# A change to a kernel

A Trainium2 kernel in raw Bass. Each change is traced through the code before it is run; then its result is given, and at the end why.

## The inputs

From the reference program:

~~~python
kernel_name = 'mk_macaron_d1_jaxref_r4_01f609'
_drawn_inputs = setup_inputs
def setup_inputs(seed: int=0):
    np.random.seed(seed)
    _w = jnp.asarray
    def _L0_attn_setup():
        import jax, jax.numpy as jnp
        import numpy as np
        HEAD_NUM = 16
        NEG_BIG = 1000000.0
        key = jax.random.key(seed)
        ks = jax.random.split(key, 5)
        E = 256
        B, S = (1, 1024)
        x = jax.random.normal(ks[0], (B, S, E), dtype=jnp.float32)
        W1 = jax.random.normal(ks[1], (E, 3 * E), dtype=jnp.float32) * (1.0 / np.sqrt(E))
        b1 = jax.random.normal(ks[2], (3 * E,), dtype=jnp.float32) * 0.02
        Wp = jax.random.normal(ks[3], (E, E), dtype=jnp.float32) * (1.0 / np.sqrt(E))
        bp = jax.random.normal(ks[4], (E,), dtype=jnp.float32) * 0.02
        return {'x': x, 'W1': W1, 'b1': b1, 'Wp': Wp, 'bp': bp}
    _L0_attn_in = _L0_attn_setup()
    def _L0_ffn_setup():
        import jax, jax.numpy as jnp
        import numpy as np
        NUM_EXPERTS = 8
        EXPERT_CAPACITY = 2.0
        key = jax.random.key(seed)
        k1, k2, k3, k4 = jax.random.split(key, 4)
        B, T, C, H, E = (4, 1024, 256, 1024, NUM_EXPERTS)
        x = jax.random.normal(k1, (B, T, C), jnp.float32)
        gate_w = jax.random.normal(k2, (C, E), jnp.float32) * 0.02
        w1 = jax.random.normal(k3, (E, C, H), jnp.float32) * 0.02
        w2 = jax.random.normal(k4, (E, H, C), jnp.float32) * 0.02
        return {'x': x, 'gate_w': gate_w, 'w1': w1, 'w2': w2}
    _L0_ffn_in = _L0_ffn_setup()
    _d = {'L0_attn_x': _L0_attn_in['x'], 'L0_attn_W1': _L0_attn_in['W1'], 'L0_attn_b1': _L0_attn_in['b1'], 'L0_attn_Wp': _L0_attn_in['Wp'], 'L0_attn_bp': _L0_attn_in['bp'], 'L0_ffn_gate_w': _L0_ffn_in['gate_w'], 'L0_ffn_w1': _L0_ffn_in['w1'], 'L0_ffn_w2': _L0_ffn_in['w2']}
    _x0 = _d['L0_attn_x']
    _d['L0_attn_x'] = jax.random.normal(jax.random.fold_in(jax.random.key(seed), 1), (4, 1024, 256), dtype=_x0.dtype)
    del _x0
    return _d
def setup_inputs(seed=0):
    import zlib
    import numpy as np
    out = dict(_drawn_inputs(seed))
    spreads = {}
    factors = {'L0_attn_bp': 2.937}
    for name, (base, spread) in spreads.items():
        noise = np.random.default_rng([zlib.crc32(name.encode()), seed]).standard_normal(out[name].shape)
        drawn = base * np.exp(spread * noise) if base else spread * noise
        out[name] = jnp.asarray(drawn.astype(out[name].dtype))
    for name, factor in factors.items():
        out[name] = (out[name] * factor).astype(out[name].dtype)
    return out
~~~

## The kernel

This version passes the check below. Parts that the changes do not touch are left out, as marked.

~~~python
from contextlib import ExitStack
import concourse.bass as bass
from concourse import mybir
ALU = mybir.AluOpType
ACT = mybir.ActivationFunctionType
AX = mybir.AxisListType
F32 = mybir.dt.float32
F32R = mybir.dt.float32r
BF16 = mybir.dt.bfloat16
F16 = mybir.dt.float16
I32 = mybir.dt.int32
U32 = mybir.dt.uint32
P = 128
PAD = 32
BANK = 512
# ... lines 16 to 19 left out
class Shapes:
    def __init__(self, x, gate_w, w1):
        self.B, self.T, self.C = x.shape
        self.E = gate_w.shape[1]
        self.H = w1.shape[2]
        self.CAP = 2 * self.T // self.E
        self.TT = self.T // P
        self.KC = self.C // P
        self.J = self.H // P
        self.BE = self.B * self.E
        self.ROW = self.C + self.E
        self.SH = self.CAP // P
        self.ST = self.B * self.SH
        self.U = 2 * self.E
        self.Q = self.ST // 2
        assert self.CAP == 2 * P and self.KC == 2 and self.ST == 8 and self.TT == 8 and self.E == 8
class Ring:
    def __init__(self, sem, depth):
        self.sem, self.depth = sem, depth
    def start(self, eng):
        eng.sem_inc(self.sem, self.depth)
    def wait_free(self, eng, k):
        eng.wait_ge(self.sem, k + 1)
    def emptied(self, ins):
        ins.then_inc(self.sem, 1)
    def wait_emptied(self, eng, k):
        eng.wait_ge(self.sem, k + 1 + self.depth)
class Chain:
    def __init__(self, eng, sem, base=0):
        self.eng, self.sem, self.base, self.n = eng, sem, base, 0
    def did(self, ins):
        ins.then_inc(self.sem, 1)
        self.n += 1
    def settle(self):
        self.eng.wait_ge(self.sem, self.base + self.n)
    def pause(self):
        self.settle()
        self.eng.sem_inc(self.sem, 1)
        self.n += 1
class Moments:
    DVE_STEPS = 3
    def __init__(self, s, sb, sem, tag):
        self.s = s
        self.stats = sb(f"stats{tag}", [P, s.TT, 6], F32)
        self.mv = sb(f"mean_var{tag}", [P, s.TT, 2], F32)
        self.ve = sb(f"var_eps{tag}", [P, s.TT], F32)
        self.rstd = sb(f"rstd{tag}", [P, s.TT], F32)
        self.dve = sem(f"norm_dve{tag}")
        self.var_ready = sem(f"var_ready{tag}")
# ... lines 69 to 78 stand in the diff
        self.ex = sb(f"ex{tag}", [P, s.TT, s.E], F32)
        self.tot = sb(f"tot{tag}", [P, s.TT], F32)
        self.inv = sb(f"inv{tag}", [P, s.TT], F32)
        self.wide = sb(f"wide{tag}", [P, 2 * P], F32)
        self.row_ready = sem(f"row_ready{tag}")
        self.turned = sem(f"turned{tag}")
        self.turn_ring = Ring(sem(f"turn_free{tag}"), turn.shape[1] if turn is not None else 1)
        own = lambda name, shared: sem(f"{name}{tag}") if like is None else shared
        self.wide_ready = own("wide_ready", like and like.wide_ready)
        self.wide_copied = own("wide_copied", like and like.wide_copied)
        self.score_ready = own("score_ready", like and like.score_ready)
        self.sub_ready = own("sub_ready", like and like.sub_ready)
        self.ex_ready = sem(f"ex_ready{tag}")
        self.prob_ready = sem(f"prob_ready{tag}")
        self.table_out = sem(f"table_out{tag}")
def gate_stats(g, dve, chain, x):
    s = g.s
    for t in range(s.TT):
        last = dve.bn_stats(g.stats[:, t, :], x[:, t, :])
    chain.did(last)
    chain.pause()
    for t in range(s.TT):
        last = dve.bn_aggr(g.mv[:, t, :], g.stats[:, t, :])
    chain.did(last)
    chain.settle()
    dve.tensor_scalar(g.ve[:], g.mv[:, :, 1], LN_EPS, None, ALU.add).then_inc(g.var_ready, 1)
def gate_rstd(g, pool, b, power):
    pool.wait_ge(g.var_ready, b + 1)
    pool.tensor_tensor(g.rstd[:], g.ve[:], power[:], ALU.pow).then_inc(g.rstd_ready, 1)
def gate_rows(g, dve, b, x):
    s = g.s
    dve.wait_ge(g.rstd_ready, b + 1)
    dve.wait_ge(g.table_out, 16 * (b + 1))
    for t in range(s.TT):
        last = dve.tensor_scalar(g.row[:, t, 0:s.C], x[:, t, :], g.mv[:, t, 0:1], g.rstd[:, t:t + 1],
                                 ALU.subtract, ALU.mult)
    last.then_inc(g.row_ready, 1)
def gate_turn(g, pe, n, ident):
# ... lines 117 to 119 left out
    for t in range(4):
        last = pe.transpose(g.turn[:, n % g.turn_ring.depth, t * P:(t + 1) * P],
                            g.row[:, 4 * half + t, c * P:(c + 1) * P], ident[:])
# ... lines 123 to 133 left out
def gate_score_turn(g, pe, nth, score, ident):
    pe.wait_ge(g.wide_copied, nth + 1)
    for n in range(2):
        last = pe.transpose(score[:, n * P:(n + 1) * P], g.wide[:, n * P:(n + 1) * P], ident[:])
    return last
def by_tile(g, score):
    return score.rearrange("p (n q e) -> p q n e", n=2, q=4)[:, :, :, 0:g.s.E]
def gate_copy(g, act, n):
    c, half = n // 2, n % 2
    act.wait_ge(g.turned, n + 1)
    g.turn_ring.emptied(act.activation(g.xT[:, c, half * BANK:(half + 1) * BANK],
                                       g.turn[:, n % g.turn_ring.depth, :], ACT.Copy))
def gate_exp(g, act, b):
    act.wait_ge(g.sub_ready, b + 1)
    act.activation(g.ex[:], g.sub[:], ACT.Exp).then_inc(g.ex_ready, 1)
def gate_softmax_front(g, dve, chain, score):
    s = g.s
    split = lambda v: v.rearrange("p (q n) -> p q n", n=2)
    chain.did(dve.tensor_reduce(split(g.top[:]), by_tile(g, score), AX.X, ALU.max))
    chain.settle()
    return dve.tensor_tensor(g.sub[:].rearrange("p (q n) e -> p q n e", n=2), by_tile(g, score),
                             split(g.top[:]).unsqueeze(3).to_broadcast([P, 4, 2, s.E]), ALU.subtract)
def gate_softmax_back(g, dve, chain, nth, prob, b):
    s = g.s
    dve.wait_ge(g.ex_ready, nth + 1)
    chain.did(dve.tensor_reduce(g.tot[:], g.ex[:], AX.X, ALU.add))
    chain.settle()
    chain.did(dve.reciprocal(g.inv[:], g.tot[:]))
    chain.settle()
    chain.did(dve.tensor_tensor(g.row[:, :, s.C:s.ROW], g.ex[:],
                                g.inv[:].unsqueeze(2).to_broadcast([P, s.TT, s.E]), ALU.mult))
    chain.settle()
    dve.tensor_copy(prob[:, ds(b * s.TT * s.E, s.TT * s.E)].rearrange("p (t e) -> p t e", t=s.TT),
                    g.row[:, :, s.C:s.ROW]).then_inc(g.prob_ready, 1)
def gate_table(g, sp, nth, table, b):
    s = g.s
    sp.wait_ge(g.prob_ready, nth + 1)
    dst = table.rearrange("(b t p) r -> b p t r", b=s.B, p=P)[b]
    sp.dma_start(dst, g.row[:]).then_inc(g.table_out, 16)
def gate_start(g, eng):
    eng.sem_inc(g.table_out, 16)
    g.turn_ring.start(eng)
def norm_block(nc, s, c, x, table, acc, prob):
# ... lines 177 to 187 stand in the diff
        pairs = [gates[b:b + 2] for b in range(0, s.B, 2)]
        block = ctx.enter_context(nc.Block())
        @block.sync
        def _(sp):
            for b, g in batches:
                gate_start(g, sp)
# ... lines 194 to 204 stand in the diff
            for b, g in batches:
                gate_rstd(g, pool, 0, c.power)
            make_more_constants(nc, c, s, pool)
        @block.tensor
        def _(pe):
            pe.wait_ge(c.first_made, 2)
            pe.wait_ge(c.gate_in, 16)
            for pair in pairs:
                for n in range(4):
                    for g in pair:
                        gate_turn(g, pe, n, c.ident)
            for b, g in batches:
                g.turn_ring.wait_emptied(pe, 3)
                gate_score(g, pe, c.gate, g.turn[:, 0, 0:2 * P])
            for b, g in batches:
                gate_score_turn(g, pe, b, g.score[:], c.ident).then_inc(g.score_ready, 1)
        @block.scalar
        def _(act):
            for pair in pairs:
                for n in range(4):
                    for g in pair:
                        gate_copy(g, act, n)
            for b, g in batches:
                gate_exp(g, act, b)
        @block.vector
        def _(dve):
            chains = [Chain(dve, g.dve) for g in gates]
            for b, g in batches:
                dve.wait_ge(x_loaded[b], 16)
                gate_stats(g, dve, chains[b], xin[b])
                if b:
                    gate_rows(gates[b - 1], dve, 0, xin[b - 1])
            gate_rows(gates[-1], dve, 0, xin[-1])
            dve.wait_ge(c.made, c.MADE)
            convert_constants(nc, c, dve)
            for b, g in batches:
                gate_score_copy(g, dve, b, g.turn[:, 0, 0:2 * P])
            for b, g in batches:
                dve.wait_ge(g.score_ready, b + 1)
# ... lines 244 to 249 stand in the diff
        self.sem = lambda n: ctx.enter_context(nc.semaphore(n))
        self.gate_w = gate_w
        self.gate = sb("gate", [P, s.KC, PAD], F32)
        self.ident = sb("ident", [P, P], F32)
        self.identb = sb("identb", [P, P], BF16)
        self.ones = sb("ones", [P, P], BF16)
        self.upto = sb("upto", [P, P], BF16)
        self.later = sb("later", [P, P], BF16)
        self.slot = sb("slot", [P, s.CAP], F16)
        self.tok = sb("tok", [P, s.TT], F16)
        self.first = sb("first", [P, s.B, s.SH], F32)
        self.digit_i = sb("digit_i", [P, DIGITS + 2, 3], I32)
        self.digit_f = sb("digit_f", [P, DIGITS + 2], F32)
        self.power = sb("power", [P, s.TT], F32)
        self.blank = self.sem("blank")
        self.made = self.sem("made")
        self.first_made = self.sem("first_made")
        self.gate_blank = self.sem("gate_blank")
        self.gate_in = self.sem("gate_in")
        self.converted = self.sem("converted")
        self.acc_init = self.sem("acc_init")
    MADE = 8
    def patterns(self, s, sb):
        self.slot_i = sb("slot_i", [P, s.CAP], I32)
        self.tok_i = sb("tok_i", [P, s.TT], I32)
        self.first_i = sb("first_i", [P, s.B, s.SH], I32)
        self.shift = sb("shift", [P, DIGITS + 2, 3], I32)
        self.value = sb("value", [P, DIGITS + 2, 3], I32)
def make_constants(nc, c, s, pool):
    pool.memset(c.gate[:], 0.0).then_inc(c.gate_blank, 1)
# ... lines 280 to 285 left out
def make_more_constants(nc, c, s, pool):
# ... lines 287 to 302 left out
    pool.iota(c.first_i[:], pattern=[[s.T, s.B], [0, s.SH]], base=0, channel_multiplier=0).then_inc(c.made, 1)
# ... lines 304 to 310 left out
class Route:
    def __init__(self, nc, s, c, sb, sem, count, run, lists, prob, index):
        self.nc, self.s, self.c, self.prob, self.index = nc, s, c, prob, index
        B, E, TT, BE = s.B, s.E, s.TT, s.BE
        self.thr = sb("thr", [P, BE], I32)
        self.base = sb("base", [P, 3, BE], I32)
        self.trial = sb("trial", [P, 3, BE], I32)
        self.kept = sb("kept", [P, 3, BE], F32)
        self.add = sb("add", [P, BE], I32)
        self.tries = sb("tries", [P, 3, B, TT, E], BF16)
        self.over = sb("over", [P, B, TT, E], BF16)
        self.equal = sb("equal", [P, B, TT, E], BF16)
        self.need = sb("need", [P, BE], F32)
        self.fits = sb("fits", [P, B, TT, E], BF16)
        self.taken = sb("taken", [P, B, TT, E], BF16)
        self.rank = sb("rank", [P, E, B, TT], F32)
        self.hot = sb("hot", [P, 2, TT, s.CAP], F16)
        self.count, self.run, self.lists = count, run, lists
        self.dve, self.tried, self.counted = sem("route_dve"), sem("tried"), sem("counted")
        self.hot_ready, self.listed, self.index_ready = sem("hot_ready"), sem("listed"), sem("index_ready")
def route_search(r, dve):
    s, c = r.s, r.c
    B, TT, E = s.B, s.TT, s.E
    pv = r.prob[:].rearrange("p (b t e) -> p b t e", b=B, t=TT)
    def spread(v):
        return v.rearrange("p (b e) -> p b e", b=B).unsqueeze(2).to_broadcast([P, B, TT, E])
# ... lines 337 to 379 left out
    chain.did(dve.tensor_tensor(r.fits[:], r.run.rearrange("p t (b e) -> p b t e", b=B), spread(r.need[:]), ALU.is_le))
# ... lines 381 to 385 left out
    chain.did(dve.tensor_tensor(r.rank[:].rearrange("p e b t -> p b t e"),
                                r.run.rearrange("p t (b e) -> p b t e", b=B), r.fits[:], ALU.mult))
# ... lines 388 to 401 left out
        for n in (TOGETHER * i + k for k in range(TOGETHER)):
            for m in range(3):
                pe.wait_ge(r.tried, 3 * n + m + 1)
                last = totals(r.count[:, m, :], lambda t: r.tries[:, m, :, t, :])
            last.then_inc(r.counted, 1)
    pe.wait_ge(r.tried, 3 * (DIGITS + 1) + 1)
    totals(r.count[:, 0, :], lambda t: r.over[:, :, t, :])
    running(r.equal).then_inc(r.counted, 1)
    pe.wait_ge(r.tried, 3 * (DIGITS + 1) + 2)
    running(r.fits).then_inc(r.counted, 1)
def route_hot(r, dve, u, first, last):
    s = r.s
    for n in range(first, last):
        ins = dve.tensor_scalar(r.hot[:, n // s.TT, n % s.TT, :], r.c.slot[:],
                                r.rank[:].rearrange("p e b t -> p (e b t)")[:, ds(2 * s.TT * u + n, 1)], None, ALU.is_equal)
    if last == 2 * s.TT:
        ins.then_inc(r.hot_ready, 1)
def route_list(r, pe, u, first=False):
    s = r.s
    if not first:
        pe.wait_ge(r.index_ready, u)
    pe.wait_ge(r.hot_ready, u + 1)
    for b in range(2):
        for h in range(s.SH):
            for t in range(s.TT):
                last = pe.matmul(r.lists[:, b * s.SH + h:b * s.SH + h + 1], r.hot[:, b, t, h * P:(h + 1) * P],
                                 r.c.tok[:, t:t + 1], start=(t == 0), stop=(t == s.TT - 1))
    last.then_inc(r.listed, 1)
def route_index(r, dve, u, half):
    s = r.s
# ... lines 432 to 438 stand in the diff
    FIRST, LOOP = 2, 4
    LOOPS = (U - 2 * FIRST) // LOOP
    TURN_AT = 5
    HOT = 4
    with ExitStack() as ctx:
# ... lines 444 to 449 stand in the diff
        w2_hi, w2_lo = (sb(n, [P, 2, J, C], F32R) for n in ("w2_hi", "w2_lo"))
# ... lines 451 to 457 stand in the diff
        turn = ps("turn", [P, KC, BANK])
        up = ps("up", [P, 2, BANK])
        down = ps("down", [P, 2, BANK])
        chosen = ps("chosen", [P, BANK])
        r = Route(nc, s, c, sb, sem, turn[:, 0, 0:3 * s.BE].rearrange("p (m k) -> p m k", m=3),
                  up[:, 0, 0:s.TT * s.BE].rearrange("p (t k) -> p t k", t=s.TT),
                  chosen[:, 0:Q], prob, index)
        w1_loaded, w2_loaded = sem("w1_loaded"), sem("w2_loaded")
        w1_hi_ready, w1_ready = sem("w1_hi_ready"), sem("w1_ready")
        w2_hi_ready, w2_ready = sem("w2_hi_ready"), sem("w2_ready")
        list_ready, pool_steps = sem("list_ready"), sem("pool_steps")
        gathered = [sem(f"gathered{k}") for k in range(2)]
        added = [sem(f"added{k}") for k in range(2)]
        turned, xs_hi_ready, gained = sem("turned"), sem("xs_hi_ready"), sem("gained")
        up_done, h_hi_ready, down_done = sem("up_done"), sem("h_hi_ready"), sem("down_done")
        turn_ring = Ring(sem("xs_ready"), KC)
        up_ring = Ring(sem("gelu_done"), 2)
        act_ring = Ring(sem("h_ready"), 2)
        down_ring = Ring(sem("y_ready"), 2)
        def dma_total(u, k):
            return 8 * Q * (u - k % 2) + 16 * Q
        def added_total(u, k):
            return dma_total(u, k) + 16 * Q
        def splits(u, k):
            return (J // 2) * (u - k % 2) + J
        def expert(u, k):
            return u // 2 if isinstance(u, int) else (u - k % 2) // 2
        def piece(weights_in, hi, lo, k, j):
            flat = lambda v: v.rearrange("p a b -> p (a b)")[:, j * WP:(j + 1) * WP]
            return flat(weights_in[:]), flat(hi[:, k]), flat(lo[:, k])
# ... lines 488 to 495 left out
        def hold(pool, sem, value):
            pool.wait_ge(sem, value)
            pool.sem_inc(pool_steps, 1)
# ... lines 499 to 504 left out
        block = ctx.enter_context(nc.Block())
        @block.sync
        def _(sp):
            w1_v = w1.rearrange("e (k p) h -> e p k h", p=P)
            w2_v = w2.rearrange("e (j p) n -> e p j n", p=P)
            sp.dma_start(w1_in[:], w1_v[0]).then_inc(w1_loaded, 16)
            sp.dma_start(w2_in[:], w2_v[0]).then_inc(w2_loaded, 16)
            with sp.Fori(0, s.E - 1) as e:
                sp.wait_ge(w1_ready, J * (e + 1))
                sp.dma_start(w1_in[:], w1_v[e + 1]).then_inc(w1_loaded, 16)
                sp.wait_ge(w2_ready, J * (e + 1))
                sp.dma_start(w2_in[:], w2_v[e + 1]).then_inc(w2_loaded, 16)
        @block.gpsimd
        def _(pool):
            down_ring.start(pool)
            act_ring.start(pool)
            up_ring.start(pool)
            turn_ring.start(pool)
            def gather(u, k, reused=True):
                if at_least(u, 2):
                    pool.wait_ge(added[k % 2], added_total(u - 4, k))
                if at_least(u, 2):
                    pool.sem_inc(pool_steps, 1)
                pool.wait_ge(r.index_ready, u + 1)
                pool.tensor_copy(lists[:, k % 4, :], index[:, ds(u * Q, Q)]).then_inc(list_ready, 1)
                if reused:
                    pool.wait_ge(turned, KC * (u - 1))
                    pool.wait_ge(gained, u - 1)
                hold(pool, list_ready, u + 1)
                for q in range(Q):
                    pool.indirect_dma_start(rows[:, k % 2, q, :], None, table,
                                            bass.IndirectOffsetOnAxis(lists[:, k % 4, q:q + 1], 0)
                                            ).then_inc(gathered[k % 2], 16)
            def add(u, k):
                pool.wait_ge(added[k % 2], added_total(u - 2, k))
                for q in range(Q):
                    hold(pool, down_ring.sem, Q * u + q + 1 + down_ring.depth)
                    pool.indirect_dma_start(acc, bass.IndirectOffsetOnAxis(lists[:, k % 4, q:q + 1], 0),
                                            y[:, k % 2, q, :], None, compute_op=ALU.add
                                            ).then_inc(added[k % 2], 16)
            def body(u, k):
                if at_least(u, 1):
# ... lines 547 to 556 stand in the diff
                pool.wait_ge(added[k], added_total(U - 2 + k, k))
        @block.tensor
        def _(pe):
            def turn_rows(u, k):
                pe.wait_ge(gathered[k % 2], dma_total(u, k))
                for kc in range(KC):
                    turn_ring.wait_free(pe, KC * u + kc)
                    for q in range(Q):
                        last = pe.transpose(turn[:, kc, q * P:(q + 1) * P],
                                            rows[:, k % 2, q, kc * P:(kc + 1) * P], c.ident[:])
                    last.then_inc(turned, 1)
            def multiply_up(u, k, j):
                b, eb = k % 2, k // 2
                if j == 0:
                    turn_ring.wait_emptied(pe, KC * u + KC - 1)
                    pe.wait_ge(w1_ready, splits(u, k))
                up_ring.wait_free(pe, J * u + j)
                terms = [(w, x, kc) for kc in range(KC)
                         for w, x in ((w1_hi, xT_hi), (w1_hi, xT_lo), (w1_lo, xT_hi))]
                for n, (w, x, kc) in enumerate(terms):
                    last = pe.matmul(up[:, j % 2, :], w[:, eb, kc, j * P:(j + 1) * P], x[:, b, kc, :],
                                     start=(n == 0), stop=(n == len(terms) - 1))
                last.then_inc(up_done, 1)
            def multiply_down(u, k, step):
                b, eb = k % 2, k // 2
                q, part = step // 2, step % 2
                if step == 0:
                    act_ring.wait_emptied(pe, J * u + J - 1)
                    pe.wait_ge(w2_ready, splits(u, k))
                if part == 0:
                    down_ring.wait_free(pe, Q * u + q)
                terms = [(h, w, j) for j in range(J)
                         for h, w in ((h_hi, w2_hi), (h_hi, w2_lo), (h_lo, w2_hi))]
                half = len(terms) // 2
                for n in range(part * half, (part + 1) * half):
                    h, w, j = terms[n]
                    last = pe.matmul(down[:, q % 2, 0:C], h[:, b, j, q * P:(q + 1) * P], w[:, eb, j, :],
# ... lines 594 to 596 left out
            def body(u, k):
                for j in range(J):
# ... lines 599 to 603 left out
                    if j == J - 2 and before(u, U - 2):
# ... lines 605 to 610 left out
            for step in range(2 * Q):
                multiply_down(U - 1, (U - 1) % LOOP, step)
        @block.scalar
        def _(act):
            def rows_hi(u, k, reused=True):
                if reused:
                    act.wait_ge(up_done, J * (u - 1))
                for kc in range(KC):
                    act.wait_ge(turned, KC * u + kc + 1)
                    act.activation(xT_hi[:, k % 2, kc, :], turn[:, kc, :], ACT.Copy).then_inc(xs_hi_ready, 1)
# ... lines 621 to 628 left out
            def body(u, k):
                for j in range(J):
                    act.wait_ge(up_done, J * u + j + 1)
                    act_ring.wait_free(act, J * u + j)
                    up_ring.emptied(act.activation(act_f[:, j % 2, :], up[:, j % 2, :], ACT.Gelu))
                    if before(u, U - 2):
# ... lines 635 to 637 left out
                        else:
                            if j == 0 and at_least(u, 2):
                                act.wait_ge(down_done, Q * (u - 1))
                            w2_piece(e, (k // 2 + 1) % 2, j)
                    if j == TURN_AT and before(u, U - 1):
                        rows_hi(u + 1, (k + 1) % LOOP, reused=at_least(u, 1))
            for j in range(J):
                w1_piece(0, 0, j)
            for j in range(J):
                w2_piece(0, 0, j)
            rows_hi(0, 0, reused=False)
            steps(act, body)
        @block.vector
        def _(dve):
            def rows_lo(u, k, reused=True):
                for kc in range(KC):
                    dve.wait_ge(xs_hi_ready, KC * u + kc + 1)
                    turn_ring.emptied(dve.tensor_tensor(xT_lo[:, k % 2, kc, :], turn[:, kc, :],
                                                        xT_hi[:, k % 2, kc, :].bitcast(F32), ALU.subtract))
                dve.wait_ge(gathered[k % 2], dma_total(u, k))
                if reused:
                    down_ring.wait_emptied(dve, Q * (u - 3) - 1)
                dve.tensor_scalar(gain[:, k, :], rows[:, k % 2, :, ds(C + expert(u, k), 1)].rearrange("p q a -> p (q a)"),
                                  0.5, None, ALU.mult).then_inc(gained, 1)
            def w1_piece(e, eb, j):
                dve.wait_ge(w1_hi_ready, J * e + j + 1)
                whole, hi, lo = piece(w1_in, w1_hi, w1_lo, eb, j)
                dve.tensor_tensor(lo, whole, hi.bitcast(F32), ALU.subtract).then_inc(w1_ready, 1)
            def w2_piece(e, eb, j):
                dve.wait_ge(w2_hi_ready, J * e + j + 1)
                whole, hi, lo = piece(w2_in, w2_hi, w2_lo, eb, j)
                dve.tensor_tensor(lo, whole, hi.bitcast(F32), ALU.subtract).then_inc(w2_ready, 1)
            def scale(u, k, q):
                if q == 0:
                    dve.wait_ge(gained, u + 1)
                    dve.wait_ge(added[k % 2], added_total(u - 2, k))
                dve.wait_ge(down_done, Q * u + q + 1)
                down_ring.emptied(dve.tensor_scalar(y[:, k % 2, q, :], down[:, q % 2, 0:C],
                                                    gain[:, k, q:q + 1], None, ALU.mult))
            def body(u, k):
                for j in range(J):
                    if j == 0 and not (known(u) and u < 2):
                        dve.wait_ge(down_done, Q * (u - 1))
                    up_ring.wait_emptied(dve, J * u + j)
                    dve.tensor_copy(h_hi[:, k % 2, j, :], act_f[:, j % 2, :]).then_inc(h_hi_ready, 1)
# ... lines 683 to 687 left out
                    dve.wait_ge(h_hi_ready, J * u + j + 1)
                    act_ring.emptied(dve.tensor_tensor(h_lo[:, k % 2, j, :], act_f[:, j % 2, :],
                                                       h_hi[:, k % 2, j, :].bitcast(F32), ALU.subtract))
                    if at_least(u, 1) and j >= 2 and j % 2 == 0:
                        scale(u - 1, (k - 1) % LOOP, j // 2 - 1)
                    if j == TURN_AT and before(u, U - 1):
                        rows_lo(u + 1, (k + 1) % LOOP, reused=not (known(u) and u < 3))
                if before(u, U - 2):
                    route_index(r, dve, u + 2, k % 2)
                if at_least(u, 1):
                    scale(u - 1, (k - 1) % LOOP, Q - 1)
            route_search(r, dve)
            route_hot(r, dve, 0, 0, 2 * s.TT)
            for j in range(J):
# ... lines 702 to 704 left out
            for j in range(J):
                w2_piece(0, 0, j)
            route_index(r, dve, 1, 1)
            rows_lo(0, 0, reused=False)
            steps(dve, body)
            for q in range(Q):
                scale(U - 1, (U - 1) % LOOP, q)
class Segment:
    FILLS = ("x", "qk", "v", "max", "top", "out", "att", "proj", "row", "gate")
    HIGHS = ("x", "qk", "att")
    def __init__(self, steps, before=None):
        self.steps = list(steps)
        fills = [s for s in self.steps if s[0] in self.FILLS]
        highs = [s for s in fills if s[0] in self.HIGHS]
        self.fills, self.highs = len(fills), len(highs)
        self.fill_first = before.fills if before else 0
        self.high_first = before.highs if before else 0
        self.fill_place = {s: k for k, s in enumerate(fills)}
        self.high_place = {s: k for k, s in enumerate(highs)}
        assert len(self.fill_place) == len(fills)
class Banks:
    def __init__(self, seg, ring, filled, highs, per_batch, b):
        self.seg, self.ring, self.filled, self.highs = seg, ring, filled, highs
        assert per_batch[0] % ring.depth == 0, per_batch
        again = (per_batch[0] * b, per_batch[1] * b) if seg.fill_first else (0, 0)
        self.first, self.high_first = seg.fill_first + again[0], seg.high_first + again[1]
# ... lines 731 to 742 left out
def attention_block(nc, s, c, x1, W1, b1, Wp, bp, x2, table, prob):
    B, T, C, TT, KC = s.B, s.T, s.C, s.TT, s.KC
# ... lines 745 to 769 left out
    TURNS = [(ch, half) for ch in range(KC) for half in range(2)]
# ... lines 771 to 812 left out
    ROW = [("row", ch, half) for ch, half in TURNS]
# ... lines 814 to 816 left out
    TAIL = {(4, 4): ATT, (4, 5): PROJ[:4], (4, 6): PROJ[4:] + [("send",)], (4, 7): [("gate_stats",)],
            (4, 8): [("rows",)], (4, 9): ROW, (4, 11): [("gate",)]}
# ... lines 819 to 823 left out
    END = Segment(list(once([s for g in (1, 2, 3) for s in group(g, ahead=g < 3, nxt=g < 2)], RESIDUAL))
                  + [("weigh", 3, N - 1), ("sums", 3, 1), ("out", 3, 1)] + ATT + PROJ
                  + [("send",), ("gate_stats",), ("rows",)] + ROW + [("gate",)], HEAD)
    with ExitStack() as ctx:
        sb = lambda n, sh, d: ctx.enter_context(nc.sbuf_tensor(n + "_a", sh, d))
        ps = lambda n, sh: ctx.enter_context(nc.psum_tensor(n + "_a", sh, F32))
        sem = lambda n: c.sem(n + "_a")
        bankA, bankB, bankO = ps("bankA", [P, 3, BANK]), ps("bankB", [P, 4, BANK]), ps("bankO", [P, 1, BANK])
        gsb = lambda n, sh, d: ctx.enter_context(nc.sbuf_tensor(n, sh, d))
        m1 = Moments(s, gsb, c.sem, "_x1")
        g_ = Gate(s, gsb, c.sem, None, None, "_a")
        xin = sb("xin", [P, TT, C], F32)
        xres = sb("xres", [P, TT, C], F32)
        att = sb("att", [P, TT, C], F32)
# ... lines 838 to 841 left out
        wp_hi, wp_lo = (sb(n, [P, KC, C], F32R) for n in ("wp_hi", "wp_lo"))
        bqk = sb("bqk", [P, HG], F32)
        bv = sb("bv", [P, NH, D], F32)
        bo = sb("bo", [P, C], F32)
# ... lines 846 to 867 left out
        x1_v = x1.rearrange("(b t p) c -> b p t c", b=B, p=P)
        x2_v = x2.rearrange("(b t p) c -> b p t c", b=B, p=P)
# ... lines 870 to 885 left out
        flat = g_.row[:].rearrange("p t r -> p (t r)")
        W1_in = flat[:, 0:KC * PART * NH].rearrange("p (k h r) -> p k h r", k=KC, r=PART)
        Wp_in = flat[:, KC * PART * NH:KC * (PART * NH + C)].rearrange("p (k n) -> p k n", k=KC)
# ... lines 889 to 895 left out
        block = ctx.enter_context(nc.Block())
        @block.sync
        def _(sp):
            def walk(seg, b):
                A = banks(seg, b)
                for step in seg.steps:
# ... lines 902 to 904 left out
                    elif kind == "weights":
                        sp.dma_start(W1_in.rearrange("p k h r -> p k (h r)"), W1.rearrange("(k p) n -> p k n", p=P)).then_inc(w_loaded, 16)
                        sp.dma_start(Wp_in, Wp.rearrange("(k p) n -> p k n", p=P)).then_inc(w_loaded, 16)
                        with nc.allow_non_contiguous_dma(reason="biases, a few hundred bytes each"):
# ... lines 909 to 914 left out
                            sp.dma_start(bo[:], bp.unsqueeze(0).to_broadcast([P, C])).then_inc(b_loaded, 16)
# ... lines 916 to 920 left out
                    elif kind == "residual":
                        sp.wait_ge(x2_out, 16 * (b + 1))
                        sp.sem_inc(sp_steps, 1)
                        sp.dma_start(xres[:], x1_v[b]).then_inc(res_loaded, 16)
                    elif kind == "spill":
                        g, k = a[0], a[0] % NS
                        A.wait_emptied(sp, ("qk", g, 1))
                        sp.sem_inc(sp_steps, 1)
                        if seg is not HEAD or g > 5:
                            for half in range(2):
                                sp.wait_ge(stacked[k][half], STACKING * turn_of(g - 2, b))
                                sp.sem_inc(sp_steps, 1)
                        for row, rows, part, first in ((0, q_rows, qk_hi, 0), (D, q_rows, qk_lo, 0), (0, k_rows, qk_hi, G * D),
                                                       (D, k_rows, qk_lo, G * D), (2 * D, k_rows, qk_hi, G * D)):
                            sp.dma_start(rows[k, row:row + D].rearrange("r h t -> h r t"),
                                         part[first:first + G * D, :].bitcast(F32)).then_inc(spilled, 16)
                    elif kind == "stack":
# ... lines 938 to 940 left out
                        sp.sem_inc(sp_steps, 1)
                        if (seg is not HEAD) or g > 5:
                            sp.wait_ge(ex_used, N * nth(g - 2, b) + (2 * HT if half == 0 else N))
                        for row, stack, rows, first, n in ((0, sq, q_rows, 0, 2 * D), (2 * D, sq, q_rows, 0, 2 * D + 1),
                                                           (0, sk, k_rows, 0, 2 * D), (2 * D, sk, k_rows, D, 2 * D)):
                            sp.dma_start(stack[row:row + n, k, :, cut].bitcast(F32),
                                         rows[k, first:first + n, :, cut]).then_inc(stacked[k][half], 16)
# ... lines 948 to 955 left out
                    elif kind == "gate":
                        gate_table(g_, sp, b, table, b)
            for r in (ringA, ringB, ringO):
                r.start(sp)
            sp.sem_inc(g_.table_out, 16)
            sp.sem_inc(x2_out, 16)
            walk(HEAD, -1)
            with sp.Fori(0, B - 1) as b:
                walk(LOOP, b)
            walk(END, B - 1)
            sp.wait_ge(x2_out, 16 * (B + 1))
            sp.wait_ge(g_.table_out, 16 * (B + 1))
        @block.gpsimd
        def _(pool):
            def walk(seg, b):
                for step in seg.steps:
# ... lines 972 to 983 left out
                    elif kind == "bias":
                        pool.wait_ge(res_loaded, 16 * (b + 1))
                        pool.tensor_tensor(xres[:], xres[:], bo[:].unsqueeze(1).to_broadcast([P, TT, C]), ALU.add).then_inc(biased, 1)
                    elif kind == "weigh" and crosses(a[1]):
                        g, i = a
                        ringB.wait_emptied(pool, score_bank(g, b, i, G - 1))
                        pool.sem_inc(pool_steps, 1)
# ... lines 991 to 994 left out
            with pool.Fori(0, B - 1) as b:
                walk(LOOP, b)
            walk(END, B - 1)
        @block.tensor
        def _(pe):
# ... lines 1000 to 1008 left out
            def walk(seg, b):
                A = banks(seg, b)
                for step in seg.steps:
                    kind, a = step[0], step[1:]
                    if kind in ("x", "att", "row"):
                        src = {"x": xin, "att": att, "row": g_.row}[kind]
# ... lines 1015 to 1029 left out
                    elif kind == "qk":
                        g, half = a
                        if seg is HEAD and g == 4:
# ... lines 1033 to 1039 left out
                    elif kind == "v":
                        k = A.fill(pe, step)
                        for n in range(2):
                            last = rows_by(bankA[:, k, n * C:(n + 1) * C], (xT_hi, xT_lo), (wv_hi, wv_lo), 2 * a[0] + n)
                        last.then_inc(A_filled, 1)
                    elif kind == "proj":
# ... lines 1046 to 1048 left out
                        rows_by(bankA[:, k, 0:C], (rT_hi, rT_lo), (wp_hi, wp_lo), a[0]).then_inc(A_filled, 1)
                    elif kind == "max":
# ... lines 1051 to 1054 left out
                        if seg is HEAD and a == (4,) + EARLY[0]:
# ... lines 1056 to 1098 left out
                    elif kind == "gate":
                        A.wait_emptied(pe, ROW[-1])
# ... lines 1101 to 1104 left out
            with pe.Fori(0, B - 1) as b:
                walk(LOOP, b)
            walk(END, B - 1)
        @block.scalar
        def _(act):
            def walk(seg, b):
                A = banks(seg, b)
                for step in seg.steps:
# ... lines 1113 to 1123 left out
                    elif kind == "qk":
                        g, half = a
                        k = A.take(act, step)
                        if half == 0 and not (seg is HEAD and g == 4):
# ... lines 1128 to 1130 left out
                    elif kind == "scores":
                        g, i, h = a
                        act.wait_ge(B_filled, score_bank(g, b, i, h) + 1)
                        if h == 0 and not (seg is HEAD and i < NX):
# ... lines 1135 to 1145 left out
            with act.Fori(0, B - 1) as b:
                walk(LOOP, b)
            walk(END, B - 1)
        @block.vector
        def _(dve):
            def walk(seg, b):
# ... lines 1152 to 1154 left out
                for step in seg.steps:
# ... lines 1156 to 1201 left out
                    elif kind == "top":
                        k = A.take(dve, step)
                        g = a[0]
                        if not (seg is HEAD and g == 4):
# ... lines 1206 to 1216 left out
                    elif kind == "proj":
                        if a[0] == 0:
                            dve.wait_ge(biased, b + 1)
                        k = A.take(dve, step)
                        ringA.emptied(dve.tensor_tensor(xres[:, a[0], :], bankA[:, k, 0:C], xres[:, a[0], :], ALU.add))
                    elif kind == "send":
                        A.wait_emptied(dve, PROJ[-1])
                        dve.sem_inc(x2_ready, 1)
                    elif kind == "gate_stats":
                        gate_stats(g_, dve, gate, xres)
                    elif kind == "rows":
                        gate_rows(g_, dve, b, xres)
                    elif kind == "row":
                        k = A.take(dve, step)
                        ringA.emptied(dve.tensor_copy(g_.xT[:, a[0], a[1] * HALF:(a[1] + 1) * HALF], bankA[:, k, :]))
                    elif kind == "gate":
                        k = A.bank(step)
                        gate_score_copy(g_, dve, b, bankA[:, k, 0:2 * P])
                        A.take(dve, step)
                        ringA.emptied(gate_softmax_front(g_, dve, gate, bankA[:, k, 2 * P:4 * P]))
                        gate_softmax_back(g_, dve, gate, b, prob, b)
                assert norm.n in (0, Moments.DVE_STEPS) and gate.n in (0, Gate.DVE_STEPS)
            walk(HEAD, -1)
            with dve.Fori(0, B - 1) as b:
                walk(LOOP, b)
            walk(END, B - 1)
def macaron_layer(nc, x, W1, b1, Wp, bp, gate_w, w1, w2, out):
    s = Shapes(x, gate_w, w1)
    with ExitStack() as ctx:
        c = Constants(nc, ctx, s, gate_w)
        prob = ctx.enter_context(nc.sbuf_tensor("prob", [P, s.BE * s.TT], F32))
        index = ctx.enter_context(nc.sbuf_tensor("index", [P, s.E * s.ST], U32))
# ... lines 1249 to 1256 stand in the diff
_OUTS = [((4, 1024, 256), "float32")]
def kernel(**inputs):
    import numpy as _np
    import concourse.bacc as _bacc
    from concourse import mybir as _mybir
    from concourse.bass_utils import run_bass_kernel_spmd as _run
    nc = _bacc.Bacc("TRN2", target_bir_lowering=False, num_devices=1)
    arrays, args = {}, []
    for name in _INS:
        a = _np.ascontiguousarray(inputs[name])
        arrays[f"in_{name}_dram"] = a
        args.append(nc.dram_tensor(f"in_{name}_dram", a.shape, _mybir.dt.from_np(a.dtype), kind="ExternalInput").ap())
    for i, (shape, dtype) in enumerate(_OUTS):
        dt = _mybir.dt.from_np(_np.dtype(dtype))
        args.append(nc.dram_tensor(f"out_{i}_dram", shape, dt, kind="ExternalOutput").ap())
    macaron_layer(nc, *args)
    r = _run(nc, [arrays], core_ids=[0])
    got = tuple(r.results[0][f"out_{i}_dram"] for i in range(len(_OUTS)))
    return got[0]
~~~

## The check

Each version is built for the chip and then run in the instruction-level simulator with its race detector on. The run must end, and the outputs must be finite and agree with the reference within bounds. A version can fail by a data race, a semaphore race, a deadlock, NaN or inf, wrong values, a read of memory that it has not written, or a refusal by the build. The simulator fills memory that was never written with NaN and refuses most reads of bytes that still belong to an earlier tile.

## Change 1, to the kernel above

~~~diff
--- before.py
+++ after.py
@@ -69,10 +69,10 @@
         self.rstd_ready = sem(f"rstd_ready{tag}")
 class Gate(Moments):
     DVE_STEPS = Moments.DVE_STEPS + 4
-    def __init__(self, s, sb, sem, turn, score, tag, like=None):
+    def __init__(self, s, sb, sem, turn, score, tag, like=None, row=None):
         super().__init__(s, sb, sem, tag)
         self.turn, self.score = turn, score
-        self.row = sb(f"row{tag}", [P, s.TT, s.ROW], F32)
+        self.row = sb(f"row{tag}", [P, s.TT, s.ROW], F32) if row is None else row
         self.xT = sb(f"xT{tag}", [P, s.KC, s.T], F32)
         self.top = sb(f"top{tag}", [P, s.TT], F32)
         self.sub = sb(f"sub{tag}", [P, s.TT, s.E], F32)
@@ -177,11 +177,12 @@
     with ExitStack() as ctx:
         sb = lambda n, sh, d: ctx.enter_context(nc.sbuf_tensor(n, sh, d))
         ps = lambda n, sh: ctx.enter_context(nc.psum_tensor(n, sh, F32))
+        rows = [sb(f"row_n{b}", [P, s.TT, s.ROW], F32) for b in range(s.B)]
         xin = [sb(f"xin{b}", [P, s.TT, s.C], F32) for b in range(s.B)]
         gates = []
         for b in range(s.B):
             gates.append(Gate(s, sb, c.sem, ps(f"turn_n{b}", [P, 1, BANK]), ps(f"score_n{b}", [P, 2 * P]), f"_n{b}",
-                              like=gates[0] if gates else None))
+                              like=gates[0] if gates else None, row=rows[b]))
         x_loaded = [c.sem(f"x_loaded{b}") for b in range(s.B)]
         c.patterns(s, sb)
         batches = list(enumerate(gates))
@@ -194,11 +195,9 @@
                 sp.dma_start(xin[b][:], x.rearrange("b (t p) c -> b p t c", p=P)[b]).then_inc(x_loaded[b], 16)
             sp.wait_ge(c.gate_blank, 1)
             sp.dma_start(c.gate[:, :, 0:s.E], c.gate_w.rearrange("(k p) e -> p k e", p=P)).then_inc(c.gate_in, 16)
-            sp.dma_start(acc, x.rearrange("b t c -> (b t) c")).then_inc(c.acc_init, 16)
             for b, g in batches:
                 gate_table(g, sp, 0, table, b)
-            for b, g in batches:
-                sp.wait_ge(g.table_out, 32)
+            sp.dma_start(acc, x.rearrange("b t c -> (b t) c")).then_inc(c.acc_init, 16)
         @block.gpsimd
         def _(pool):
             make_constants(nc, c, s, pool)
@@ -244,6 +243,7 @@
                 gate_softmax_front(g, dve, chains[b], g.score[:]).then_inc(g.sub_ready, 1)
             for b, g in batches:
                 gate_softmax_back(g, dve, chains[b], 0, prob, b)
+    return [g.table_out for g in gates]
 class Constants:
     def __init__(self, nc, ctx, s, gate_w):
         sb = lambda n, sh, d: ctx.enter_context(nc.sbuf_tensor(n, sh, d))
@@ -432,7 +432,7 @@
     dve.wait_ge(r.listed, u + 1)
     first = r.c.first[:].rearrange("p b h -> p (b h)")[:, half * s.Q:(half + 1) * s.Q]
     dve.tensor_tensor(r.index[:, ds(u * s.Q, s.Q)], r.lists, first, ALU.add).then_inc(r.index_ready, 1)
-def experts_block(nc, s, c, w1, w2, table, acc, prob, index, tag):
+def experts_block(nc, s, c, w1, w2, table, acc, prob, index, tag, table_out=()):
     J, KC, Q, U, C, H = s.J, s.KC, s.Q, s.U, s.C, s.H
     W = Q * P
     WP = KC * H // J
@@ -444,6 +444,7 @@
         sb = lambda n, sh, d: ctx.enter_context(nc.sbuf_tensor(n + tag, sh, d))
         ps = lambda n, sh: ctx.enter_context(nc.psum_tensor(n + tag, sh, F32))
         sem = lambda n: c.sem(n + tag)
+        h_hi, h_lo = (sb(n, [P, 2, J, W], F32R) for n in ("h_hi", "h_lo"))
         w1_in = sb("w1_in", [P, KC, H], F32)
         w2_in = sb("w2_in", [P, J, C], F32)
         w1_hi, w1_lo = (sb(n, [P, 2, KC, H], F32R) for n in ("w1_hi", "w1_lo"))
@@ -451,7 +452,6 @@
         rows = sb("rows", [P, 2, Q, s.ROW], F32)
         xT_hi, xT_lo = (sb(n, [P, 2, KC, W], F32R) for n in ("xs_hi", "xs_lo"))
         act_f = sb("act_f", [P, 2, W], F32)
-        h_hi, h_lo = (sb(n, [P, 2, J, W], F32R) for n in ("h_hi", "h_lo"))
         gain = sb("gain", [P, 4, Q], F32)
         y = sb("y", [P, 2, Q, C], F32)
         lists = sb("slots", [P, 4, Q], U32)
@@ -547,10 +547,12 @@
                     add(u - 1, (k - 1) % LOOP)
                 if before(u, U - 2):
                     gather(u + 2, (k + 2) % LOOP)
+            for written in table_out:
+                pool.wait_ge(written, 32)
+            for k in range(2):
+                pool.dma_start(y[:, k, 0, :], w1[0, 0:P, 0:C]).then_inc(added[k], 16 * Q)
+                gather(k, k, reused=False)
             pool.wait_ge(c.acc_init, 16)
-            for k in range(2):
-                pool.dma_start(y[:, k, 0, :], acc[0:P, :]).then_inc(added[k], 16 * Q)
-                gather(k, k, reused=False)
             steps(pool, body)
             add(U - 1, (U - 1) % LOOP)
             for k in range(2):
@@ -1249,8 +1251,8 @@
         table = nc.dram_tensor("table", (s.B * s.T, s.ROW), F32).ap()
         x1 = nc.dram_tensor("x1", (s.B * s.T, s.C), F32).ap()
         x2 = out.rearrange("b t c -> (b t) c")
-        norm_block(nc, s, c, x, table, x1, prob)
-        experts_block(nc, s, c, w1, w2, table, x1, prob, index, "_1")
+        table_out = norm_block(nc, s, c, x, table, x1, prob)
+        experts_block(nc, s, c, w1, w2, table, x1, prob, index, "_1", table_out)
         attention_block(nc, s, c, x1, W1, b1, Wp, bp, x2, table, prob)
         experts_block(nc, s, c, w1, w2, table, x2, prob, index, "_2")
 _INS = ["L0_attn_x", "L0_attn_W1", "L0_attn_b1", "L0_attn_Wp", "L0_attn_bp", "L0_ffn_gate_w", "L0_ffn_w1", "L0_ffn_w2"]
~~~

### Trace

1. The hunks in order.
- `Gate.__init__` gains `row=None`. `self.row` is either allocated there or taken from the caller.
- `norm_block` allocates `rows`, four `row_n{b}` tiles, before `xin`, and passes `row=rows[b]`.
- SP in `norm_block`: the `acc` DMA moves behind the four `gate_table` calls, and the waits `sp.wait_ge(g.table_out, 32)` are removed.
- `norm_block` returns the four `table_out` semaphores.
- `experts_block` gains `table_out=()`.
- `h_hi, h_lo` become its first SBUF allocations and leave their old place.
- Pool: four waits on `written` at 32 are added. The dummy DMA into `y` reads `w1[0, 0:P, 0:C]` instead of `acc[0:P, :]`. The wait on `c.acc_init` moves behind the two prologue gathers.
- `macaron_layer` passes the returned list to the first experts block only.

2. Names and space. A row tile is 8 * 264 * 4 = 8448 bytes per partition, and four make 33792. They were allocated inside `Gate` under the names `row_n0` to `row_n3`. The names and the sum are unchanged, only the position moves. `Gate(s, gsb, c.sem, None, None, "_a")` in attention omits `row` and still gets its own tile. `h_hi` and `h_lo` are each 2 * 8 * 512 * 4 = 32768 bytes, also only moved. There is no growth in either block. The return stands at function level, and `gates` is in scope.

3. What may still be in flight when `norm_block` ends? Four table DMAs read `row_n{b}` and write `table`, and one DMA reads `x` and writes `acc`. The row tiles are released when the `ExitStack` closes, so any compute write that reuses their bytes must follow the completion of the DMA that reads them. Completion is the full count: 16 from `eng.sem_inc(g.table_out, 16)` plus 16 from the DMA makes 32. The Trainium skill's DMA page says only the full increment shows that all the data landed.

4. Which experts tiles lie on those bytes? Both functions are called with `c`, `prob` and `index` already allocated. `rows` is the first allocation in one and `h_hi` the first in the other, so both start at the same base. Rows cover bytes 0 to 33791 from that base. `h_hi` covers 0 to 32767 and `h_lo` 32768 to 65535. All row bytes are therefore inside `h_hi` and the first 1024 bytes of `h_lo`. `w1_in` starts at 65536. The SP prologue loads of `w1_in` and `w2_in`, which wait on nothing in the new block, miss the rows by a wide margin.

5. Can the first write of `h_hi` overtake a table DMA? The printed writer is `dve.tensor_copy(h_hi[:, k % 2, j, :], act_f[:, j % 2, :])`, after `up_ring.wait_emptied(dve, J * u + j)`. Going backwards at u=0, j=0:
- The ring is emptied by ScalarE's Gelu, which waits `up_done` 1.
- That comes from `multiply_up`, which waits for `turn_ring` to be emptied.
- That follows the transposes, which wait `gathered[0]` at `dma_total(0, 0)` = 8*4*0 + 64 = 64.
- The four gathers giving 64 are issued by Pool behind all four `pool.wait_ge(written, 32)`.

So every `h_hi` write follows all four table DMAs. `h_lo` follows `h_hi_ready`. The trip u=1 with k%2=1 is later on the same engine. The lines of the body marked 683 to 687 are left out and stand after the first `tensor_copy` of each trip, hence behind the same wait.

6. Is `table` complete before the gathers read it? The same four waits stand before both `gather(k, k, reused=False)` calls, and they cover all four batches, not just one. The two gathers together touch all four batches' rows, and that is covered.

7. Did the removed SP waits also order other things? Formerly they put SP behind the table transfers before SP loaded `w1_in`, which lies on bytes of `xin` and the other norm tiles. SP still executes `sp.wait_ge(g.prob_ready, nth + 1)` for every batch inside `gate_table`. `prob_ready` comes from VectorE's last instruction per batch. That instruction follows `ex_ready` (ScalarE finished), `score_ready` (TensorE finished) and `c.made` at `MADE`. Accesses to the released norm tiles, other than the table DMAs' reads of the row tiles, are therefore over when SP reaches the loads, with or without a barrier at the block's end. Pool's `y` and `lists` writes come behind `table_out` 32, which implies the same.

8. The `table_out` count as a semaphore question: VectorE waits `16 * (b + 1)` with b=0, so 16, met by SP's `sem_inc`. Could partial DMA increments meet it? The DMA needs `prob_ready`, which comes after that wait on VectorE, so no. Pool's 32 needs both. The semaphores are made by `c.sem`, in the outer context, so they survive the block and are not reissued.

9. `acc_init`. The `acc` DMA is later on SP but depends on nothing that depends on `acc`. The first accumulate into `acc` is `add(u - 1, ...)` in `steps(pool, body)`, guarded by `at_least(u, 1)`. `pool.wait_ge(c.acc_init, 16)` stands directly before `steps`. The prologue gathers touch `table`, `index`, `lists` and `rows`, never `acc`. In the second experts block the semaphore already holds 16, and `x2` is complete through `sp.wait_ge(x2_out, 16 * (B + 1))`.

10. The new operand. `w1` is (8, 256, 1024), so `w1[0, 0:128, 0:256]` is [128, 256] in DRAM, matching `y[:, k, 0, :]` in shape and in float32, so there is no cast. It is an input that no instruction writes. Its value never reaches an output: `scale` rewrites each `y[:, k % 2, q, :]` before `add` sends it. `scale(0, 0, 0)` waits `added_total(-2, 0)` = 32*(-2) + 128 = 64, and for u=1, k=1 it is 32*(-2) + 128 = 64. The dummy DMA still increments by 16*Q = 64, so the full transfer precedes the overwrite.

11. Does a cycle arise? Pool now waits `table_out` 32, which is fed by DMAs already issued in the earlier block. Then `gather(0, 0)` waits `index_ready` 1 from VectorE, whose route search needs `prob` and TensorE only. VectorE's weight pieces need ScalarE and SP's loads. None needs Pool beyond the ring starts, which remain ahead of the new waits. The moved `acc_init` wait needs only SP's DMA. Nothing printed closes a loop.

12. The second experts block: `table_out` is empty, so no waits. Its gathers read the table written by attention, whose SP ends with `sp.wait_ge(g_.table_out, 16 * (B + 1))`. `h_hi` at the base overlays attention tiles, whose outgoing transfers are awaited by that line and by the one for `x2_out`. Its first write is again behind gathers, far into the block.

13. Weighing. No fault found. The riskiest access is the reuse of the row tiles' bytes by `h_hi` and the first KiB of `h_lo` while the table DMAs may still be reading. It is closed by `pool.wait_ge(written, 32)` through the gather, transpose, up matmul and Gelu chain. What remains open is small: omitted lines, and how the check treats a DMA still reading a released tile. The forecast is a pass.

Verdict before the run: it passes the check (chance of passing: 91 in 100).

### Result

The version passed the check. It also gave the right result on a Trainium2 chip.

## Why change 1 passed

A near version was refused by the build:

~~~text
AssertionError: ran out of SBUF while allocating tensor h_lo_1 (dt.float32r[128, 2, 8, 512]); need 32768B, have 31424B (base=197920, top=229344)
  line 1256, in macaron_layer: experts_block(nc, s, c, w1, w2, table, x1, prob, index, "_1", table_out)
  line 453, in experts_block: h_hi, h_lo = (sb(n, [P, 2, J, W], F32R) for n in ("h_hi", "h_lo"))
  line 453, in <genexpr>: h_hi, h_lo = (sb(n, [P, 2, J, W], F32R) for n in ("h_hi", "h_lo"))
  line 443, in <lambda>: sb = lambda n, sh, d: ctx.enter_context(nc.sbuf_tensor(n + tag, sh, d))
~~~

From that version to this one:

~~~diff
--- before.py
+++ after.py
@@ -174,8 +174,9 @@
     eng.sem_inc(g.table_out, 16)
     g.turn_ring.start(eng)
-def norm_block(nc, s, c, x, table, acc, prob, rows):
+def norm_block(nc, s, c, x, table, acc, prob):
     with ExitStack() as ctx:
         sb = lambda n, sh, d: ctx.enter_context(nc.sbuf_tensor(n, sh, d))
         ps = lambda n, sh: ctx.enter_context(nc.psum_tensor(n, sh, F32))
+        rows = [sb(f"row_n{b}", [P, s.TT, s.ROW], F32) for b in range(s.B)]
         xin = [sb(f"xin{b}", [P, s.TT, s.C], F32) for b in range(s.B)]
         gates = []
@@ -444,4 +445,5 @@
         ps = lambda n, sh: ctx.enter_context(nc.psum_tensor(n + tag, sh, F32))
         sem = lambda n: c.sem(n + tag)
+        h_hi, h_lo = (sb(n, [P, 2, J, W], F32R) for n in ("h_hi", "h_lo"))
         w1_in = sb("w1_in", [P, KC, H], F32)
         w2_in = sb("w2_in", [P, J, C], F32)
@@ -451,5 +453,4 @@
         xT_hi, xT_lo = (sb(n, [P, 2, KC, W], F32R) for n in ("xs_hi", "xs_lo"))
         act_f = sb("act_f", [P, 2, W], F32)
-        h_hi, h_lo = (sb(n, [P, 2, J, W], F32R) for n in ("h_hi", "h_lo"))
         gain = sb("gain", [P, 4, Q], F32)
         y = sb("y", [P, 2, Q, C], F32)
@@ -550,5 +551,5 @@
                 pool.wait_ge(written, 32)
             for k in range(2):
-                pool.sem_inc(added[k], 16 * Q)
+                pool.dma_start(y[:, k, 0, :], w1[0, 0:P, 0:C]).then_inc(added[k], 16 * Q)
                 gather(k, k, reused=False)
             pool.wait_ge(c.acc_init, 16)
@@ -1251,8 +1252,6 @@
         x1 = nc.dram_tensor("x1", (s.B * s.T, s.C), F32).ap()
         x2 = out.rearrange("b t c -> (b t) c")
-        with ExitStack() as early:
-            rows = [early.enter_context(nc.sbuf_tensor(f"row_n{b}", [P, s.TT, s.ROW], F32)) for b in range(s.B)]
-            table_out = norm_block(nc, s, c, x, table, x1, prob, rows)
-            experts_block(nc, s, c, w1, w2, table, x1, prob, index, "_1", table_out)
+        table_out = norm_block(nc, s, c, x, table, x1, prob)
+        experts_block(nc, s, c, w1, w2, table, x1, prob, index, "_1", table_out)
         attention_block(nc, s, c, x1, W1, b1, Wp, bp, x2, table, prob)
         experts_block(nc, s, c, w1, w2, table, x2, prob, index, "_2")
~~~

The easiest break is the reuse of the row tiles. `norm_block` now closes without awaiting its table DMAs, and its four `row_n{b}` tiles, 4 * 8448 = 33792 bytes per partition, start at the same base as `h_hi` in the experts block. They fall under all of `h_hi` (32768 bytes) and the first 1024 bytes of `h_lo`. `pool.wait_ge(written, 32)`, run for all four semaphores before either prologue gather, keeps this right: the first `h_hi` write needs `up_done`, which needs the transposes, which wait for `gathered` at 64. By the Trainium skill's DMA page, only the full increment shows that the data has landed. The same waits put the whole `table` before the gathers.

The near version kept the rows in an outer `early` stack around both blocks. Their 33792 bytes then stayed allocated through `experts_block`, and the message reports `h_lo_1` needing 32768 with 31424 left, short by 1344. The rule is the message's: tiles alive together must fit below `top`. Allocating `rows` first inside `norm_block` frees those bytes at its end. Putting `h_hi, h_lo` first places late-written tiles over them, while `w1_in`, loaded at once, begins at offset 65536, past every row. That reuse, with its first write held behind the table DMAs, passed the simulator and gave the right result on the chip.

The trace in hindsight. The forecast was right. Steps 4 and 5 decided it: the overlap in bytes, then the chain from the four `table_out` waits to the first `h_hi` write. The recounts hold: 33792 bytes of rows, 1024 of them under `h_lo`, `gathered` at 64, `added_total` 64 for both trips. Step 2 rightly found no growth, because the rows are not live during `experts_block`; the near version shows what keeping them live costs. Step 5 named left-out body lines and placed them behind the same wait; step 11 leaned on the printed lines only. The result settles the doubt left in step 13, a DMA still reading a released tile: the check accepted it here.

To carry over. When a wait for outgoing DMAs moves from the end of one block into the next, compute which new tiles cover the source bytes and follow each one's first write back to the moved wait. If the sources are instead kept alive across both blocks, add their bytes to the second block's total.
